# A change to a kernel

A Trainium2 kernel in raw Bass. Each change is traced through the code before it is run; then its result is given, and at the end why.

## The inputs

From the reference program:

~~~python
kernel_name = 'mk_macaron_d1_jaxref_r4_07f131'
~~~

The reference program's inputs, by name, type and shape:

~~~text
L0_attn_x: float32 [4, 1024, 256]
L0_attn_ln1_w: float32 [256]
L0_attn_ln2_w: float32 [256]
L0_attn_wq: float32 [256, 256]
L0_attn_wk: float32 [256, 256]
L0_attn_wv: float32 [256, 256]
L0_attn_wo: float32 [256, 256]
L0_attn_wi: float32 [256, 16]
L0_attn_bi: float32 [16]
L0_attn_wf: float32 [256, 16]
L0_attn_bf: float32 [16]
L0_attn_w_gate: float32 [256, 704]
L0_attn_w_up: float32 [256, 704]
L0_attn_w_down: float32 [704, 256]
L0_ffn_gate_W: float32 [8, 256]
L0_ffn_gate_b: float32 [8]
L0_ffn_wi_W: float32 [1024, 256]
L0_ffn_wi_b: float32 [1024]
L0_ffn_wo_W: float32 [256, 1024]
L0_ffn_wo_b: float32 [256]
L0_ffn_lora_A: float32 [8, 4, 256]
L0_ffn_lora_B: float32 [8, 1024, 4]
~~~

## The kernel

This version passes the check below. Parts that the changes do not touch are left out, as marked.

~~~python
import numpy as np
import concourse.bass as bass
import concourse.mybir as mybir
from concourse.alu_op_type import AluOpType as ALU
P = 128
N_SEQ, SEQ, D = 4, 1024, 256
TILES = 4
BLOCK = TILES * P
BLOCKS = N_SEQ * SEQ // BLOCK
DC = D // P
F = 1024
FT = F // P
E, R = 8, 4
ER = E * R
GW = E + ER
H, HD = 16, 16
# ... lines 17 to 19 left out
IT = -(-I // P)
KI = D + 2 * H
QUAD = 4
NQ = H // QUAD
SLOTS = 6
STACK = SLOTS * HD
# ... lines 26 to 30 left out
class Signal:
    def __init__(self, sem, per, step=1):
        self.sem, self.per, self.step = sem, per, step
# ... lines 34 to 57 stand in the diff
        if steps:
            yield steps
def build(nc, a, out):
    from contextlib import ExitStack
    ctx = ExitStack()
    with ctx:
        def sb(name, shape, dt=F32):
            return ctx.enter_context(nc.sbuf_tensor(name, shape, dt))
        def sig(name, per=1, step=1):
            return Signal(ctx.enter_context(nc.semaphore(name)), per, step)
        ident = sb("ident", [P, P])
# ... lines 69 to 89 left out
        ln2 = sb("ln2", [P, DC])
# ... lines 91 to 109 left out
        fT = narrow[0:H].rearrange("h (j t) -> h j t", j=TILES)
# ... lines 111 to 119 left out
        hn = sb("hn", [P, TILES, D])
        hT_h, hT_l = pair("hT", [P, DC, BLOCK])
# ... lines 122 to 131 left out
        decay = sb("decay", [P, TILES * H + DC * TILES])
# ... lines 133 to 148 left out
        psum = [ctx.enter_context(nc.psum_tensor(f"bank{n}", [P, 512], F32)) for n in range(8)]
        T, U, A = psum[0:2], psum[2:4], psum[4:8]
        parts_d = nc.dram_tensor("parts_scratch", (2, 3, H, HD, BLOCK), BF16).ap()
        f_d = nc.dram_tensor("f_scratch", (TILES, NQ, QUAD * P), F32).ap()
        s_const = sig("const_loaded", 1, 16)
        s_early = [sig(f"early_loaded{n}", 1, 16) for n in range(5)]
        s_early_hi, s_early_lo = sig("early_hi"), sig("early_lo")
        s_late = [sig(f"late_loaded{n}", 1, 16) for n in range(2)]
        s_late_hi, s_late_lo = sig("late_hi"), sig("late_lo")
        s_setup = sig("setup_done")
        n_setup = 7
        s_xin = sig("x_loaded", 1, 16)
        s_xout = sig("x_stored", 1, 16)
        f_stats, f_mean, f_var = sig("f_stats", TILES), sig("f_mean", 6), sig("f_var")
        f_rstd, f_xn, f_xb = sig("f_rstd"), sig("f_xn", TILES), sig("f_xb")
# ... lines 164 to 170 stand in the diff
        a_tr, a_hh, a_hl = sig("a_tr", 2 * DC), sig("a_hh", 2 * DC), sig("a_hl", 2 * DC)
        a_q, a_q32 = sig("a_q", DC), sig("a_q32", DC)
        a_pa, a_r1, a_pb, a_pc = sig("a_pa", 2 * DC), sig("a_r1", 2 * DC), sig("a_pb", 2 * DC), sig("a_pc", 2 * DC)
        a_kv, a_k32, a_g, a_clip = sig("a_kv", 2 * TILES), sig("a_k32", TILES), sig("a_g", TILES), sig("a_clip", TILES)
        a_i, a_tf, a_v, a_f = sig("a_i", TILES), sig("a_tf", TILES), sig("a_v", TILES), sig("a_f", TILES)
        a_kT, a_fT, a_fTs, a_cum = sig("a_kT", DC), sig("a_fT"), sig("a_fTs", 2), sig("a_cum", TILES)
        a_dT, a_dec = sig("a_dT"), sig("a_dec")
        d_parts = sig("d_parts", 2 * 3 * DC, 16)
        d_f = sig("d_f", NQ, 16)
        d_stack = sig("d_stack", 3 * 2 * SLOTS, 16)
        d_fb = [sig(f"d_fb{n}", TILES, 16) for n in range(NQ)]
        a_D, a_S, a_P, a_wv, a_O = (sig(n, TILES * NQ) for n in ("a_D", "a_S", "a_P", "a_wv", "a_O"))
        a_oi, a_t1, a_o, a_den, a_y = sig("a_oi", TILES), sig("a_t1", TILES), sig("a_o", TILES), sig("a_den", 3 * TILES), sig("a_y", TILES)
        a_state, a_cm, a_cb = sig("a_state", TILES), sig("a_cm", TILES), sig("a_cb", 2 * TILES + 2)
        a_yT, a_yh, a_yl, a_wo, a_x2 = (sig(n, TILES) for n in ("a_yT", "a_yh", "a_yl", "a_wo", "a_x2"))
        a_gu, a_th, a_m1, a_m, a_mh, a_ml, a_md = sig("a_gu", 2 * IT), sig("a_th", IT), sig("a_m1", IT), sig("a_m", IT), sig("a_mh", IT), sig("a_ml", IT), sig("a_md", IT)
        a_x3 = sig("a_x3", TILES)
        woT = a["wo"].rearrange("(c p) n -> p c n", p=P)
        half_ft = FT // 2
        early = [(z, a["wi"][0:P], wi_h[:, 0], wi_l[:, 0]), (xc, a["wi"][P:D], wi_h[:, 1], wi_l[:, 1]),
# ... lines 191 to 198 left out
        late = [(rows_of("wq"), wq_h, wq_l, ln1, 1.0), (rows_of("wkv"), wkv_h, wkv_l, ln1, 1.0),
# ... lines 200 to 204 left out
        def late_stage(n):
            hi = late[n][1]
            rows, c, cols = hi.shape
            return arena[0:rows, n % 2, 0:c * cols].rearrange("p (c n) -> p c n", c=c)
        consts = [(ident[:], a["ident"]), (ident4[:], a["ident4"]), (headmask[:], a["headmask"]),
# ... lines 210 to 213 left out
                  (gate_bias[:], a["gate_bias"].partition_broadcast(P)),
                  (ln1[:], a["ln1"]), (ln2[:], a["ln2"])]
        def flat(ap):
# ... lines 217 to 245 stand in the diff
            def load_x(b):
                sp.dma_start(x_in[:], a["x"][bass.ds(b, 1)].rearrange("a j p d -> p (a j) d")).then_inc(s_xin.sem, 16)
            sp.dma_start(x_in[:], a["x"][0].rearrange("j p d -> p j d")).then_inc(s_xin.sem, 16)
            for n, (stage, src, hi, lo) in enumerate(early):
# ... lines 250 to 252 left out
                sp.dma_start(dst, src).then_inc(s_early[n].sem, 16)
                if n == 0:
                    for to, of in consts:
                        sp.dma_start(to, of).then_inc(s_const.sem, 16)
            for n, (src, hi, lo, _, _) in enumerate(late):
                sp.wait_ge(s_late_lo.sem, s_late_lo.at(0, late_count(n - 1) if n > 1 else 0))
                sp.dma_start(late_stage(n), src).then_inc(s_late[n % 2].sem, 16)
# ... lines 260 to 274 stand in the diff
                    sp.wait_ge(sem.sem, sem.at(b, DC * (u + 1)))
                    for m in range(DC):
                        sp.dma_start(parts_d[u, n, m * HH:(m + 1) * HH].rearrange("h e t -> (h e) t"), part[:, m]
# ... lines 278 to 284 stand in the diff
                sp.wait_ge(s_const.sem, s_const.at(len(consts), 0))
                sp.wait_ge(d_parts.sem, value)
                if j:
                    sp.wait_ge(a_S.sem, a_S.at(b, (j - 1) * NQ))
                else:
                    sp.wait_ge(a_S.sem, a_S.at(b - 1, TILES * NQ))
                tokens = slice(j * P, (j + 1 if j else 2) * P)
                to = slice(j % 2 * P, (j % 2 + 1 if j else 2) * P)
                for u, (dst, order) in enumerate(((qs, (0, 0, 1, 1, 0, 2)), (ks, (0, 1, 0, 1, 2, 0)))):
                    for slot, n in enumerate(order):
                        sp.dma_start(dst[slot * HD:(slot + 1) * HD, :, to],
                                     parts_d[u, n, :, :, tokens].rearrange("h e t -> e h t")).then_inc(d_stack.sem, 16)
            def load_f(b, u):
                j, g = divmod(u, NQ)
                value = held(sp, d_f.at(b, NQ))
                sp.wait_ge(s_const.sem, s_const.at(len(consts), 0))
                sp.wait_ge(d_f.sem, value)
                sp.wait_ge(a_P.sem, a_P.at(b, u - NQ + 1))
# ... lines 303 to 320 stand in the diff
            nc.gpsimd.memset(minus_half[:], -0.5).then_inc(s_setup.sem, 1)
            def stats(run, b, first, k):
                if isinstance(run, int) and run == 0:
# ... lines 324 to 326 left out
            def normal(run, b, first, k):
                pool.wait_ge(f_xn.sem, f_xn.at(run, TILES))
                x = x_in if first else x_out
                bias = half_wo_b[:].unsqueeze(1).to_broadcast([P, TILES, D])
                nc.gpsimd.tensor_tensor(x[:], x[:], bias, ALU.add).then_inc(f_xb.sem, 1)
            def tr(run, b, first, k):
# ... lines 333 to 344 left out
            def split(b, u):
                for m in range(DC):
                    n = DC * u + m
                    pool.wait_ge(a_pb.sem, a_pb.at(b, n + 1))
                    nc.gpsimd.tensor_tensor(pc[:, m], r1[:, m], pb[:, m], ALU.subtract).then_inc(a_pc.sem, 1)
            def mix(b, u):
# ... lines 351 to 359 left out
                nc.gpsimd.tensor_tensor(wv[:, heads], vp[:, j, heads], w, ALU.mult).then_inc(a_wv.sem, 1)
            def aln2(b, k):
# ... lines 362 to 365 left out
                nc.gpsimd.tensor_tensor(xc[:], xc[:], z[:], ALU.add).then_inc(a_xx.sem, 1)
            def gu(b, i):
                rows = P if i < IT - 1 else last_rows
                pool.wait_ge(a_mh.sem, a_mh.at(b, i + 1))
                if i > 1:
                    pool.wait_ge(a_md.sem, a_md.at(b, i - 1))
# ... lines 372 to 378 stand in the diff
            nc.scalar.mul(half_wo_b[:], wo_b, 0.5).then_inc(s_setup.sem, 1)
            for n, (stage, src, hi, lo) in enumerate(early):
                act.wait_ge(s_early[n].sem, s_early[n].at(1, 0))
                nc.scalar.copy(flat(hi), flat(stage[0:hi.shape[0]])).then_inc(s_early_hi.sem, 1)
                if lo is None:
                    act.wait_ge(s_early_lo.sem, s_early_lo.at(n + 1, 0))
                    nc.scalar.copy(hi[LS:LS + 1], flat(stage[LS:LS + 1])).then_inc(s_early_hi.sem, 1)
            def late_hi(n):
                src, hi, lo, factors, const = late[n]
# ... lines 388 to 392 left out
            def tr(run, b, first, k):
                for c in range(DC):
                    act.wait_ge(f_tr.sem, f_tr.at(run, c + 1))
                    act.wait_ge(f_up.sem, f_up.at(run - 1, FT))
                    nc.scalar.copy(xT_h[:, c], T[c][:]).then_inc(f_xh.sem, 1)
            def lora(run, b, first, k):
                act.wait_ge(f_uT.sem, f_uT.at(run, 1))
                nc.scalar.copy(u_st[0:2 * ER], T[1][0:2 * ER]).then_inc(f_uh.sem, 1)
                act.wait_ge(f_ul.sem, f_ul.at(run - 1, 1))
                nc.scalar.copy(u_hi.bitcast(F32R), T[1][2 * ER:LS]).then_inc(f_uh.sem, 1)
            def relu(run, b, first, f):
                act.wait_ge(f_up.sem, f_up.at(run, f + 1))
                act.wait_ge(f_dn.sem, f_dn.at(run, f - 1))
                nc.scalar.activation(r_h[:, f % 2], U[f % 2][:], ACT.Relu).then_inc(f_rh.sem, 1)
            def atr(b, k):
# ... lines 408 to 417 stand in the diff
                    act.wait_ge(a_tr.sem, a_tr.at(b, DC + c + 1))
                    act.wait_ge(a_kv.sem, a_kv.at(b, 2 * TILES))
                    nc.scalar.copy(hT_h[:, c], A[c][:]).then_inc(a_hh.sem, 1)
            def q(b, m):
                act.wait_ge(a_q.sem, a_q.at(b, m + 1))
                act.wait_ge(a_oi.sem, a_oi.at(b - 1, TILES))
                nc.scalar.copy(q32[:, m], A[2 + m][:]).then_inc(a_q32.sem, 1)
                act.wait_ge(d_parts.sem, d_parts.at(b - 1, 6 * DC))
                nc.scalar.copy(pa[:, m], A[2 + m][:]).then_inc(a_pa.sem, 1)
                second_part(b, m)
            def second_part(b, n):
                act.wait_ge(a_r1.sem, a_r1.at(b, n + 1))
                nc.scalar.copy(pb[:, n % DC], r1[:, n % DC]).then_inc(a_pb.sem, 1)
            def kv(b, j):
                act.wait_ge(a_kv.sem, a_kv.at(b, 2 * j + 1))
                act.wait_ge(a_state.sem, a_state.at(b - 1, TILES))
                nc.scalar.copy(k32[:, j], A[0][:, 0:D]).then_inc(a_k32.sem, 1)
# ... lines 435 to 438 left out
                nc.scalar.activation(fg[:, j], g32[:, j, H:2 * H], ACT.Tanh, scale=0.5).then_inc(a_tf.sem, 1)
            def kT(b, k):
                act.wait_ge(d_parts.sem, d_parts.at(b, 3 * DC))
# ... lines 442 to 447 stand in the diff
                act.wait_ge(a_fT.sem, a_fT.at(b, 1))
                act.wait_ge(d_f.sem, d_f.at(b - 1, NQ))
                src = A[0][0:H].rearrange("h (j t) -> h j t", j=TILES)
                nc.scalar.copy(fTz[:, :, 1:P], src[:, :, 1:P]).then_inc(a_fTs.sem, 1)
                nc.scalar.copy(fT[:], src).then_inc(a_fTs.sem, 1)
            def dec(b, k):
                act.wait_ge(a_dT.sem, a_dT.at(b, 1))
                act.wait_ge(a_cb.sem, a_cb.at(b, 0))
                nc.scalar.copy(decay[:], A[1][:, 0:TILES * H + DC * TILES]).then_inc(a_dec.sem, 1)
            def yT_(b, j):
                act.wait_ge(a_yT.sem, a_yT.at(b, j + 1))
# ... lines 459 to 462 left out
                nc.scalar.copy(flat(yT_h[:]), A[0][:, 0:D]).then_inc(a_yh.sem, 1)
            def gu(b, i):
                rows = P if i < IT - 1 else last_rows
                act.wait_ge(a_gu.sem, a_gu.at(b, 2 * i + 1))
                nc.scalar.activation(th[:rows], A[2][:rows], ACT.Tanh, scale=0.5).then_inc(a_th.sem, 1)
                act.wait_ge(a_m.sem, a_m.at(b, i + 1))
                if i > 1:
# ... lines 470 to 476 stand in the diff
            v.memset(cb[:], 0.0).then_inc(s_setup.sem, 1)
            v.memset(keep[:], 1.0).then_inc(s_setup.sem, 1)
# ... lines 479 to 481 left out
            def split_early():
                count = 0
                for n, (stage, src, hi, lo) in enumerate(early):
# ... lines 485 to 487 left out
                    if lo is not None:
                        v.tensor_tensor(flat(lo), s, flat(hi).bitcast(F32), ALU.subtract).then_inc(s_early_lo.sem, 1)
                        continue
                    v.tensor_tensor(hi[LS:LS2], s[LS:LS2], hi[LS:LS2].bitcast(F32), ALU.subtract).then_inc(s_early_lo.sem, 1)
                    v.tensor_tensor(hi[ER:2 * ER], s[ER:2 * ER], hi[ER:2 * ER].bitcast(F32), ALU.subtract
                                    ).then_inc(s_early_lo.sem, 1)
            def late_lo(n):
                src, hi, lo, factors, const = late[n]
                dve.wait_ge(s_late[n % 2].sem, s_late[n % 2].at(n // 2 + 1, 0))
                for c in range(hi.shape[1]):
                    dve.wait_ge(s_late_hi.sem, s_late_hi.at(late_count(n) + c + 1, 0))
                    v.scalar_tensor_tensor(lo[:, c], late_stage(n)[:, c], const if factors is None else factors[:, c:c + 1],
                                           hi[:, c].bitcast(F32), ALU.mult, ALU.subtract).then_inc(s_late_lo.sem, 1)
# ... lines 501 to 512 left out
            def stats(run, b, first, k):
# ... lines 514 to 524 left out
            def normal(run, b, first, k):
# ... lines 526 to 531 left out
            def tr(run, b, first, k):
# ... lines 533 to 535 left out
            def gate(run, b, first, k):
# ... lines 537 to 553 left out
                for n in range(3):
                    v.tensor_tensor(u_rep[:, :, n].rearrange("p j (e r) -> p j e r", e=E),
                                    routed[:, :, E:GW].rearrange("p j (e r) -> p j e r", e=E),
                                    onehot[:].unsqueeze(3).to_broadcast([P, TILES, E, R]), ALU.mult).then_inc(f_u.sem, 1)
            def lora(run, b, first, k):
                dve.wait_ge(f_uh.sem, f_uh.at(run, 2))
                v.tensor_tensor(u_st[2 * ER:LS], T[1][2 * ER:LS], u_hi, ALU.subtract).then_inc(f_ul.sem, 1)
            def relu(run, b, first, f):
                dve.wait_ge(f_rh.sem, f_rh.at(run, f + 1))
                dve.wait_ge(f_dn.sem, f_dn.at(run, f - 1))
                v.scalar_tensor_tensor(r_l[:, f % 2], U[f % 2][:], 0.0, r_h[:, f % 2].bitcast(F32), ALU.max, ALU.subtract
                                       ).then_inc(f_rl.sem, 1)
            def fin(run, b, first, k):
                dve.wait_ge(f_dn.sem, f_dn.at(run, FT))
                dve.wait_ge(f_xb.sem, f_xb.at(run, 1))
                if first:
                    dve.wait_ge(a_xc.sem, a_xc.at(b - 1, 1))
# ... lines 571 to 579 stand in the diff
                moments(a_st, a_mv, a_mean, b, 0, 1e-5)
                v.scalar_tensor_tensor(a_sm[:, 0], a_mv[:, 4], 0.25, a_mv[:, 5], ALU.mult, ALU.add).then_inc(a_small.sem, 1)
                v.tensor_scalar(a_sm[:, 5], a_mv[:, 2], 1.0 / D, None, ALU.mult).then_inc(a_small.sem, 1)
                dve.wait_ge(a_small.sem, a_small.at(b, 2))
                v.scalar_tensor_tensor(a_sm[:, 5], a_mv[:, 4], 0.25, a_sm[:, 5], ALU.mult, ALU.add).then_inc(a_small.sem, 1)
            def az(b, k):
                dve.wait_ge(a_pow.sem, a_pow.at(b, 1))
                dve.wait_ge(a_xx.sem, a_xx.at(b - 1, 1))
                v.tensor_tensor(a_sm[:, 3], a_sm[:, 1], a_sm[:, 1], ALU.mult).then_inc(a_small.sem, 1)
                for j in range(TILES):
                    v.tensor_scalar(z[:, j], x_mid[:, j], a_mv[:, 3, j:j + 1], a_sm[:, 1, j:j + 1], ALU.subtract, ALU.mult
                                    ).then_inc(a_z.sem, 1)
                dve.wait_ge(a_small.sem, a_small.at(b, 4))
                v.tensor_tensor(a_sm[:, 3], a_sm[:, 3], a_sm[:, 5], ALU.mult).then_inc(a_small.sem, 1)
                dve.wait_ge(a_small.sem, a_small.at(b, 5))
                v.tensor_scalar(a_sm[:, 0], a_sm[:, 3], 1e-6, None, ALU.add).then_inc(a_small.sem, 1)
            def anormal(b, k):
                dve.wait_ge(a_pow.sem, a_pow.at(b, 2))
                dve.wait_ge(a_tr.sem, a_tr.at(b, 0))
                for j in range(TILES):
                    dve.wait_ge(a_z.sem, a_z.at(b, j + 1))
                    v.tensor_scalar(hn[:, j], z[:, j], a_sm[:, 2, j:j + 1], None, ALU.mult).then_inc(a_h.sem, 1)
# ... lines 602 to 608 stand in the diff
                    v.tensor_tensor(hT_l[:, c], A[c][:], hT_h[:, c].bitcast(F32), ALU.subtract).then_inc(a_hl.sem, 1)
            def q(b, m):
                dve.wait_ge(a_pa.sem, a_pa.at(b, m + 1))
                dve.wait_ge(a_pc.sem, a_pc.at(b, 0))
                v.tensor_tensor(r1[:, m], A[2 + m][:], pa[:, m], ALU.subtract).then_inc(a_r1.sem, 1)
            def kv(b, j):
                dve.wait_ge(a_k32.sem, a_k32.at(b, j + 1))
                dve.wait_ge(a_tf.sem, a_tf.at(b, 0))
                v.tensor_tensor(g32[:, j], A[0][:, D:D + 2 * H], gate_bias[:], ALU.add).then_inc(a_g.sem, 1)
# ... lines 618 to 621 left out
                v.tensor_tensor(vp[:, j, :, 0:HD], A[1][:, 0:D].rearrange("p (h d) -> p h d", h=H),
                                vp[:, j, :, HD:HV].to_broadcast([P, H, HD]), ALU.mult).then_inc(a_v.sem, 1)
                dve.wait_ge(a_tf.sem, a_tf.at(b, j + 1))
                v.tensor_scalar(fg[:, j], fg[:, j], 0.5, 0.5, ALU.mult, ALU.add).then_inc(a_f.sem, 1)
            def kT(b, k):
                for m in range(DC):
                    dve.wait_ge(a_pa.sem, a_pa.at(b, DC + m + 1))
                    dve.wait_ge(a_pc.sem, a_pc.at(b, m + 1))
                    v.tensor_tensor(r1[:, m], A[2 + m][:], pa[:, m], ALU.subtract).then_inc(a_r1.sem, 1)
            def fT_(b, k):
# ... lines 632 to 635 left out
            def scan(b, u):
# ... lines 637 to 639 left out
            def score(b, u):
# ... lines 641 to 646 left out
            def carry(b, j):
# ... lines 648 to 667 left out
            def state(b, j):
# ... lines 669 to 676 left out
                if j == TILES - 1:
                    v.tensor_scalar(flat(cb[:]), flat(cb[:]), keep[:, 0:1], None, ALU.mult).then_inc(a_cb.sem, 1)
                    v.tensor_scalar(keep[:], keep[:], -1.0, 1.0, ALU.mult, ALU.add).then_inc(a_cb.sem, 1)
            def yT_(b, j):
                dve.wait_ge(a_yh.sem, a_yh.at(b, j + 1))
                v.tensor_tensor(flat(yT_l[:]), A[0][:, 0:D], flat(yT_h[:]).bitcast(F32), ALU.subtract).then_inc(a_yl.sem, 1)
            def wo(b, j):
                dve.wait_ge(a_wo.sem, a_wo.at(b, j + 1))
                v.tensor_tensor(z[:, j], A[0][:, D:2 * D], z[:, j], ALU.add).then_inc(a_x2.sem, 1)
                dve.wait_ge(a_x2.sem, a_x2.at(b, j + 1))
                v.bn_stats(a_st[:, j], z[:, j]).then_inc(a_stats.sem, 1)
            def aln2(b, k):
                dve.wait_ge(a_stats.sem, a_stats.at(b, 2 * TILES))
                even, odd = a_st[:, :, 1], a_st[:, :, 4]
                v.tensor_tensor(a_mv[:, 0], even, even, ALU.mult).then_inc(a_mean.sem, 1)
                v.tensor_tensor(a_mv[:, 1], odd, odd, ALU.mult).then_inc(a_mean.sem, 1)
                v.tensor_tensor(a_mv[:, 2], a_st[:, :, 2], a_st[:, :, 5], ALU.add).then_inc(a_mean.sem, 1)
                dve.wait_ge(a_mean.sem, a_mean.at(b, 8))
                v.tensor_tensor(a_mv[:, 3], a_mv[:, 0], a_mv[:, 1], ALU.add).then_inc(a_mean.sem, 1)
                dve.wait_ge(a_mean.sem, a_mean.at(b, 9))
# ... lines 697 to 702 stand in the diff
                for j in range(TILES):
                    v.tensor_scalar(hn[:, j], z[:, j], a_sm[:, 4, j:j + 1], None, ALU.mult).then_inc(a_h.sem, 1)
            def gu(b, i):
# ... lines 706 to 708 left out
                v.scalar_tensor_tensor(gm[:rows], th[:rows], 1.0, A[2][:rows], ALU.add, ALU.mult).then_inc(a_m1.sem, 1)
                dve.wait_ge(a_m1.sem, a_m1.at(b, i + 1))
                dve.wait_ge(a_gu.sem, a_gu.at(b, 2 * i + 2))
                v.tensor_tensor(gm[:rows], A[3][:rows], gm[:rows], ALU.mult).then_inc(a_m.sem, 1)
            def mfin(b, k):
                dve.wait_ge(a_md.sem, a_md.at(b, IT))
                dve.wait_ge(a_xx.sem, a_xx.at(b, 1))
                dve.wait_ge(s_xout.sem, s_xout.at(b, 0))
                for j in range(TILES):
                    v.tensor_tensor(x_out[:, j], A[j // 2][:, (j % 2) * D:(j % 2 + 1) * D], xc[:, j], ALU.add
# ... lines 719 to 729 stand in the diff
                (lh, ll), (rh, rl) = left, right
                nc.tensor.matmul(dst, lh, rh, start=first, stop=False, **more)
                yield
                nc.tensor.matmul(dst, ll, rh, start=False, stop=False, **more)
                yield
                return nc.tensor.matmul(dst, lh, rl, start=False, stop=last, **more)
# ... lines 736 to 742 stand in the diff
                        done = nc.tensor.transpose(T[c][:, j * P:(j + 1) * P], xn[:, j, c * P:(c + 1) * P], ident[:])
                        if j == TILES - 1:
                            done.then_inc(f_tr.sem, 1)
                        yield
            def gate(run, b, first, k):
                pe.wait_ge(f_x32.sem, f_x32.at(run, DC))
                for j in range(TILES):
                    for c in range(DC):
                        done = nc.tensor.matmul(T[0][:, j * GW:(j + 1) * GW], xT[:, c, j * P:(j + 1) * P], route_w[:, c],
# ... lines 752 to 755 left out
            def up(run, b, first, f):
                if isinstance(run, int) and run == 0 and f == 0:
                    pe.wait_ge(s_early_hi.sem, s_early_hi.at(len(early) + 1, 0))
                    pe.wait_ge(s_early_lo.sem, s_early_lo.at(n_early_lo, 0))
                pe.wait_ge(f_rl.sem, f_rl.at(run, f - 1))
# ... lines 761 to 765 left out
            def lora(run, b, first, k):
                pe.wait_ge(f_u.sem, f_u.at(run, 3))
                pe.wait_ge(f_xl.sem, f_xl.at(run, DC))
                for j in range(TILES):
                    done = nc.tensor.transpose(T[1][0:LS, j * P:(j + 1) * P], flat(u_rep[:, j]), ident[:])
                    if j == TILES - 1:
                        done.then_inc(f_uT.sem, 1)
                    yield
            def act_(run, b, first, f):
                pe.wait_ge(f_ul.sem, f_ul.at(run, 1))
                pe.wait_ge(f_uh.sem, f_uh.at(run, 1))
                nc.tensor.matmul(U[f % 2][:], lora_b[0:LS2, f * P:(f + 1) * P], u_st[0:LS2], start=False, stop=True
# ... lines 778 to 783 stand in the diff
                pe.wait_ge(f_rl.sem, f_rl.at(run, f + 1))
                for j in range(TILES):
                    t = slice(j * P, (j + 1) * P)
                    done = yield from product(T[j // 2][:, tiles(j)], (r_h[:, f % 2, t], r_l[:, f % 2, t]), (wo_h[:, f], wo_l[:, f]),
                                              f == 0 and j % 2 == 0, f == FT - 1, skip_group_check=True)
                    if j == TILES - 1:
# ... lines 790 to 800 stand in the diff
            def atr2(b, k):
                pe.wait_ge(a_x2.sem, a_x2.at(b, TILES))
                pe.wait_ge(a_cb.sem, a_cb.at(b, 2 * TILES))
                for c in range(DC):
                    for j in range(TILES):
                        pe.wait_ge(a_h.sem, a_h.at(b, TILES + j + 1))
                        done = nc.tensor.transpose(A[c][:, j * P:(j + 1) * P], hn[:, j, c * P:(c + 1) * P], ident[:])
                        if j == TILES - 1:
                            done.then_inc(a_tr.sem, 1)
                        yield
            def q(b, m):
                if isinstance(b, int) and b == 0 and m == 0:
                    pe.wait_ge(s_late_lo.sem, s_late_lo.at(late_count(len(late)), 0))
                pe.wait_ge(a_m.sem, a_m.at(b - 1, IT))
                cols = slice(m * P, (m + 1) * P)
                for c in range(DC):
                    pe.wait_ge(a_hl.sem, a_hl.at(b, c + 1))
                    done = yield from product(A[2 + m][:], (wq_h[:, c, cols], wq_l[:, c, cols]), (hT_h[:, c], hT_l[:, c]),
                                              c == 0, c == DC - 1)
                    if c == DC - 1:
# ... lines 821 to 831 stand in the diff
                    for c in range(DC):
                        done = yield from product(A[n][:, 0:hi_col - lo_col], (hT_h[:, c, t], hT_l[:, c, t]),
                                                  (wkv_h[:, c, lo_col:hi_col], wkv_l[:, c, lo_col:hi_col]), c == 0, c == DC - 1)
                        if c == DC - 1:
                            done.then_inc(a_kv.sem, 1)
                        yield
            def kT(b, k):
                pe.wait_ge(a_k32.sem, a_k32.at(b, TILES))
                for m in range(DC):
                    pe.wait_ge(a_r1.sem, a_r1.at(b, m + 1))
                    for j in range(TILES):
                        done = nc.tensor.transpose(A[2 + m][:, j * P:(j + 1) * P], k32[:, j, m * P:(m + 1) * P], ident[:])
                        if j == TILES - 1:
                            done.then_inc(a_kT.sem, 1)
                        yield
            def fT_(b, k):
                pe.wait_ge(a_f.sem, a_f.at(b, TILES))
                pe.wait_ge(a_g.sem, a_g.at(b, TILES))
                for j in range(TILES):
                    done = nc.tensor.transpose(A[0][0:H, j * P:(j + 1) * P], fg[:, j], ident[:])
                    if j == TILES - 1:
                        done.then_inc(a_fT.sem, 1)
                    yield
            def dec(b, k):
                value = held(pe, a_cum.at(b, TILES))
# ... lines 857 to 868 left out
            def score(b, u):
                j, g = divmod(u, NQ)
                pe.wait_ge(d_stack.sem, d_stack.at(b, 2 * SLOTS * max(j, 1)))
# ... lines 872 to 876 left out
                for n in range(QUAD):
# ... lines 878 to 881 left out
                    yield
            def mix(b, u):
# ... lines 884 to 889 left out
                for n in range(QUAD):
                    h = QUAD * g + n
                    done = nc.tensor.matmul(A[0][:, h * HV:(h + 1) * HV], pt[:, u % 2, n * P:(n + 1) * P], vp[:, j, h],
# ... lines 893 to 899 stand in the diff
                pe.wait_ge(a_cb.sem, a_cb.at(b, 2 * j))
                t = slice(j * P, (j + 1) * P)
                for m in range(DC):
# ... lines 903 to 905 left out
                    yield
            def state(b, j):
# ... lines 908 to 915 left out
            def yT_(b, j):
                pe.wait_ge(a_y.sem, a_y.at(b, j + 1))
                pe.wait_ge(a_o.sem, a_o.at(b, j + 1))
                for c in range(DC):
                    done = nc.tensor.transpose(A[0][:, c * P:(c + 1) * P], y[:, j % 2, c * P:(c + 1) * P], ident[:])
                    if c == DC - 1:
                        done.then_inc(a_yT.sem, 1)
                    yield
            def wo(b, j):
# ... lines 925 to 930 left out
            def gu(b, i):
# ... lines 932 to 945 left out
            def mdown(b, i):
# ... lines 947 to 962 left out
def kernel(**inputs):
# ... lines 964 to 966 left out
    att = lambda name: g["L0_attn_" + name]
    ffn = lambda name: g["L0_ffn_" + name]
    cat = np.concatenate
    lora = ffn("lora_B").transpose(0, 2, 1).reshape(ER, F)
    bias = ffn("wi_b")[None]
    head = np.arange(P) // HD
    arrays = {
# ... lines 974 to 981 left out
        "ident": np.eye(P, dtype=np.float32), "ident4": np.tile(np.eye(P, dtype=np.float32), (1, QUAD)),
# ... lines 983 to 993 left out
~~~

## The check

Each version is built for the chip and then run in the instruction-level simulator with its race detector on. The run must end, and the outputs must be finite and agree with the reference within bounds. A version can fail by a data race, a semaphore race, a deadlock, NaN or inf, wrong values, a read of memory that it has not written, or a refusal by the build. The simulator fills memory that was never written with NaN and refuses most reads of bytes that still belong to an earlier tile.

## Change 1, to the kernel above

~~~diff
--- before.py
+++ after.py
@@ -34,24 +34,23 @@
     def at(self, run, count):
         value = (run * self.per + count) * self.step
         return max(value, 0) if isinstance(value, int) else value
-def iteration(ffn2, att, ffn1, ffn2_next):
-    present = {"2": ffn2, "a": att, "1": ffn1, "n": ffn2_next, "m": ffn1}
+def iteration(ffn1, ffn2, att, ffn1_next, att_next):
+    present = {"1": ffn1, "2": ffn2, "a": att, "n": ffn1_next, "m": att_next}
     order = """
-        1 load; 2 normal; a kv 0; a kv 1; 2 tr; a kv 2; 2 up 0; a kv 3; 2 up 1 & 2 gate; a kT; a fT; 2 lora; a decay;
-        2 act 0; 2 act 1; 2 up 2; 2 down 0; 2 act 2; a copy; 2 up 3; 2 down 1; 2 act 3; a stack 0; 2 down 2; 1 stats; a scan 0; a scan 1;
-        2 up 4; 2 act 4; 1 normal; a score 0; a score 1; a scan 2; a scan 3; a carry 0;
-        a mix 0 & 2 down 3; a score 2; a mix 1 & 2 up 5; 2 act 5; a score 3; a stack 2; a mix 2 & 2 down 4; a scan 4;
-        a mix 3 & 2 up 6; a sum 0; a state 0; 2 act 6; a score 4; a scan 5; 2 down 5; a score 5; a yT 0; 2 up 7; 2 act 7; a wo 0;
-        a carry 1; a scan 6;
-        a mix 4 & 2 down 6; a score 6; a scan 7; a mix 5 & 2 down 7; 2 fin; a score 7; a stack 3; a mix 6; a scan 8; a mix 7;
-        a sum 1; a state 1; a score 8; 1 tr; a yT 1; a scan 9; a score 9; 1 up 0; a wo 1; a carry 2; 1 up 1; a scan 10;
-        a mix 8 & 1 gate; a score 10; a scan 11; a mix 9; a score 11; a mix 10; a scan 12; 1 lora;
-        a mix 11; a sum 2; a state 2; 1 act 0; 1 act 1; a score 12; 1 up 2; a yT 2; a scan 13; a score 13; 1 down 0; 1 act 2; a wo 2;
-        a carry 3; a scan 14; 1 up 3; a mix 12 & 1 down 1; a score 14; 1 act 3; a scan 15; a mix 13 & 1 up 4; a score 15;
-        a mix 14 & 1 down 2; 1 act 4; a mix 15 & 1 up 5; a sum 3; a state 3; 1 down 3; 1 act 5; a yT 3; 1 up 6; a wo 3; 1 down 4;
-        a ln2; 1 act 6; 1 up 7; 1 down 5; a tr2; 1 act 7; 1 down 6; 1 down 7; 1 fin;
-        a gu 0; a gu 1; m stats; a mdown 0; a gu 2; m z; a mdown 1; a gu 3; m normal; a mdown 2; a gu 4; a mdown 3; a gu 5; m tr;
-        a mdown 4; m q 0; a mdown 5; m q 1; a mfin; n stats"""
+        a kv 0; 1 up 3; a kv 1; 1 down 1; 1 act 3; a kv 2; 1 up 4; a kv 3; 1 down 2; 1 act 4; a fT; a kT; 1 up 5; a k2; a copy;
+        1 down 3; 1 act 5; a decay; 2 stats; 1 up 6; 2 normal; 1 down 4; 1 act 6; 1 up 7; a stack 0; 1 down 5; 1 act 7; a scan 0; a scan 1;
+        a score 0; a score 1; a scan 2; a scan 3; a carry 0;
+        a mix 0 & 1 down 6; a score 2; a mix 1 & 1 down 7; 1 fin; a score 3; a stack 2; a scan 4; a mix 2; a mix 3; n load;
+        a sum 0; a state 0; 2 tr; a score 4; a scan 5; a score 5; a yT 0; 2 up 0; a wo 0; a carry 1; 2 up 1; a scan 6;
+        a mix 4 & 2 gate; a score 6; a scan 7; a mix 5; a score 7; a stack 3; a mix 6; a scan 8; 2 lora; a mix 7;
+        a sum 1; a state 1; 2 act 0; 2 act 1; a score 8; 2 up 2; a yT 1; a scan 9; a score 9; 2 down 0; 2 act 2; a wo 1; a carry 2;
+        a scan 10; a mix 8 & 2 up 3; a score 10; a scan 11; a mix 9 & 2 down 1; 2 act 3; a score 11; a mix 10 & 2 up 4;
+        a scan 12; a mix 11; a sum 2; a state 2; n stats; a score 12; 2 down 2; 2 act 4; a yT 2; n normal; a scan 13; a score 13; 2 up 5;
+        a wo 2; a carry 3; a scan 14; a mix 12 & 2 down 3; 2 act 5; a score 14; a scan 15; a mix 13 & 2 up 6; a score 15;
+        a mix 14; a mix 15; a sum 3; a state 3; 2 down 4; 2 act 6; a yT 3; 2 up 7; a wo 3; a ln2; 2 down 5; 2 act 7; a normal2; 2 down 6; a tr2;
+        2 down 7; 2 fin; a gu 0; n tr; a gu 1; n up 0; a mdown 0; n up 1 & n gate; a gu 2; m stats; a mdown 1; n lora; a gu 3; m z;
+        n act 0; n act 1; a mdown 2; m normal; a gu 4; a mdown 3; a gu 5; m tr; a mdown 4; m q 0; n up 2; a mdown 5; a mfin;
+        m q 1; n down 0; n act 2"""
     for group in order.split(";"):
         steps = [step.split() for step in group.split("&")]
         steps = [(stage, name, int(k[0]) if k else 0) for stage, name, *k in steps if present[stage]]
@@ -164,7 +163,8 @@
         f_tr, f_x32, f_xh, f_xl = sig("f_tr", DC), sig("f_x32", DC), sig("f_xh", DC), sig("f_xl", DC)
         f_route, f_sel, f_u = sig("f_route"), sig("f_sel", 6), sig("f_u", 3)
         f_uT, f_uh, f_ul = sig("f_uT"), sig("f_uh", 2), sig("f_ul")
-        f_up, f_rh, f_rl, f_dn, f_y = sig("f_up", FT), sig("f_rh", FT), sig("f_rl", FT), sig("f_dn", FT), sig("f_y", TILES)
+        f_up, f_rh, f_rl, f_dn = sig("f_up", FT), sig("f_rh", FT), sig("f_rl", FT), sig("f_dn", FT)
+        f_mid, f_out = sig("f_mid", TILES), sig("f_out", TILES)
         a_stats, a_mean, a_small = sig("a_stats", 2 * TILES), sig("a_mean", 11), sig("a_small", 7)
         a_pow = sig("a_pow", 3)
         a_z, a_h, a_xc, a_xx = sig("a_z", TILES), sig("a_h", 2 * TILES), sig("a_xc"), sig("a_xx")
@@ -217,29 +217,29 @@
             return ap.rearrange("p a b -> p (a b)") if len(ap.shape) == 3 else ap
         def held(engine, value):
             return value if isinstance(value, int) else engine.snap(value)
-        def ffn1_run(b):
-            return 0 if isinstance(b, int) and b == 0 else b * 2 - 1
         def schedule(engine, steps):
-            def play(t, run2, att, run1, run_next):
-                runs = {"1": (run1, t, True), "2": (run2, t - 2, False), "n": (run_next, t - 1, False), "a": (att,), "m": (t,)}
-                for group in iteration(run2 is not None, att is not None, run1 is not None, run_next is not None):
+            ended = object()
+            def play(t, run1, run2, run_next):
+                att = not isinstance(t, int) or 1 <= t <= BLOCKS
+                runs = {"1": (run1, t, True), "2": (run2, t - 2, False), "n": (run_next, t + 1, True),
+                        "a": (t - 1,), "m": (t,)}
+                for group in iteration(run1 is not None, run2 is not None, att, run_next is not None, run1 is not None):
                     named = [(steps.get(("a_" if stage in "am" else "f_") + name), stage, k) for stage, name, k in group]
                     running = [step(*runs[stage], k) for step, stage, k in named if step]
                     while running:
                         running = [step for step in running if step is not None and next(step, ended) is not ended]
-                    if t is first and group[0][:2] == ("1", "normal") and "setup" in steps:
-                        steps["setup"]()
-                    if t is first and group[0][:2] == ("1", "act") and group[0][2] < len(late) and "late" in steps:
+                    if isinstance(t, int) and t == -1 and group[0][1] == "normal" and "early" in steps:
+                        steps["early"]()
+                    if isinstance(t, int) and t == 0 and group[0][1] == "down" and group[0][2] < len(late) and "late" in steps:
                         steps["late"](group[0][2])
-            ended = object()
-            first = 0
-            play(first, None, None, 0, None)
-            first = None
-            play(1, None, 0, 1, 2)
-            with engine.Fori(2, BLOCKS) as t:
-                play(t, t * 2 - 2, t - 1, t * 2 - 1, t * 2)
-            play(BLOCKS, 2 * BLOCKS - 2, BLOCKS - 1, None, 2 * BLOCKS - 1)
-            play(BLOCKS + 1, 2 * BLOCKS - 1, None, None, None)
+            play(-1, None, None, 0)
+            play(0, 0, None, 1)
+            play(1, 1, None, 2)
+            with engine.Fori(2, BLOCKS - 1) as t:
+                play(t, t * 2 - 2, t * 2 - 1, t * 2)
+            play(BLOCKS - 1, 2 * BLOCKS - 4, 2 * BLOCKS - 3, None)
+            play(BLOCKS, None, 2 * BLOCKS - 2, None)
+            play(BLOCKS + 1, None, 2 * BLOCKS - 1, None)
         block = ctx.enter_context(nc.Block())
         @block.sync
         def _(sp):
@@ -260,15 +260,15 @@
             def load(run, b, first, k):
                 if isinstance(b, int) and b == 0:
                     return
-                value = held(sp, f_y.at(ffn1_run(b - 1), TILES))
+                value = held(sp, f_mid.at(b - 1, TILES))
                 sp.wait_ge(s_const.sem, s_const.at(len(consts), 0))
-                sp.wait_ge(f_y.sem, value)
+                sp.wait_ge(f_mid.sem, value)
                 load_x(b)
             def fin(run, b, first, k):
                 if not first:
-                    value = held(sp, f_y.at(run, TILES))
+                    value = held(sp, f_out.at(b, TILES))
                     sp.wait_ge(s_const.sem, s_const.at(len(consts), 0))
-                    sp.wait_ge(f_y.sem, value)
+                    sp.wait_ge(f_out.sem, value)
                     sp.dma_start(out[bass.ds(b, 1)].rearrange("a j p d -> p (a j) d"), x_out[:]).then_inc(s_xout.sem, 16)
             def store_parts(b, u):
                 for n, (sem, part) in enumerate(((a_pa, pa), (a_pb, pb), (a_pc, pc))):
@@ -278,7 +278,6 @@
                                      ).then_inc(d_parts.sem, 16)
             def q(b, m):
                 if m == DC - 1:
-                    sp.wait_ge(d_stack.sem, d_stack.at(b - 1, 3 * 2 * SLOTS))
                     store_parts(b, 0)
             def load_stack(b, j):
                 value = held(sp, d_parts.at(b, 2 * 3 * DC))
@@ -303,18 +302,19 @@
                 sp.wait_ge(a_wv.sem, a_wv.at(b, u - NQ + 1))
                 sp.dma_start(dm[:, g], f_d[j, g].partition_broadcast(P)).then_inc(d_fb[g].sem, 16)
             def fT_(b, k):
-                store_parts(b, 1)
                 sp.wait_ge(a_fTs.sem, a_fTs.at(b, 1))
                 for g in range(NQ):
                     sp.wait_ge(d_fb[g].sem, d_fb[g].at(b - 1, TILES))
                 for g in range(NQ):
                     sp.dma_start(f_d[:, g].rearrange("j (h t) -> h j t", h=QUAD), fTz[QUAD * g:QUAD * (g + 1)]).then_inc(d_f.sem, 16)
+            def k2(b, k):
+                store_parts(b, 1)
                 for u in range(NQ):
                     load_f(b, u)
             def mix(b, u):
                 if u + NQ < TILES * NQ:
                     load_f(b, u + NQ)
-            schedule(sp, {"f_load": load, "f_fin": fin, "a_q": q, "a_fT": fT_, "a_stack": load_stack, "a_mix": mix})
+            schedule(sp, {"f_load": load, "f_fin": fin, "a_q": q, "a_fT": fT_, "a_k2": k2, "a_stack": load_stack, "a_mix": mix})
             sp.wait_ge(s_xout.sem, s_xout.at(BLOCKS, 0))
         @block.gpsimd
         def _(pool):
@@ -372,7 +372,7 @@
                 nc.gpsimd.tensor_tensor(m_l[:rows, i % 2], gm[:rows], m_h[:rows, i % 2].bitcast(F32), ALU.subtract
                                         ).then_inc(a_ml.sem, 1)
             schedule(pool, {"f_stats": stats, "f_normal": normal, "f_tr": tr, "a_stats": astats, "a_z": az, "a_q": lambda b, m: split(b, 0) if m else None,
-                            "a_kT": lambda b, k: split(b, 1), "a_mix": mix, "a_ln2": aln2, "a_gu": gu})
+                            "a_k2": lambda b, k: split(b, 1), "a_mix": mix, "a_ln2": aln2, "a_gu": gu})
         @block.scalar
         def _(act):
             act.wait_ge(s_const.sem, s_const.at(len(consts), 0))
@@ -408,10 +408,10 @@
                 for c in range(DC):
                     act.wait_ge(a_tr.sem, a_tr.at(b, c + 1))
                     act.wait_ge(a_gu.sem, a_gu.at(b - 1, 2 * IT))
-                    nc.scalar.copy(hT_h[:, c], U[c][:]).then_inc(a_hh.sem, 1)
+                    nc.scalar.copy(hT_h[:, c], T[c][:]).then_inc(a_hh.sem, 1)
             def acopy(b, k):
                 act.wait_ge(a_x3.sem, a_x3.at(b - 1, TILES))
-                act.wait_ge(f_y.sem, f_y.at(ffn1_run(b), TILES))
+                act.wait_ge(f_mid.sem, f_mid.at(b, TILES))
                 nc.scalar.copy(xc[:], x_mid[:]).then_inc(a_xc.sem, 1)
             def atr2(b, k):
                 for c in range(DC):
@@ -442,6 +442,7 @@
                 for m in range(DC):
                     act.wait_ge(a_kT.sem, a_kT.at(b, m + 1))
                     nc.scalar.copy(pa[:, m], A[2 + m][:]).then_inc(a_pa.sem, 1)
+            def k2(b, k):
                 for m in range(DC):
                     second_part(b, DC + m)
             def fT_(b, k):
@@ -470,7 +471,7 @@
                     act.wait_ge(a_md.sem, a_md.at(b, i - 1))
                 nc.scalar.copy(m_h[:rows, i % 2], gm[:rows]).then_inc(a_mh.sem, 1)
             schedule(act, {"late": late_hi, "f_tr": tr, "a_copy": acopy, "f_lora": lora, "f_act": relu, "a_tr": atr, "a_q": q, "a_kv": kv, "a_kT": kT,
-                           "a_fT": fT_, "a_decay": dec, "a_yT": yT_, "a_tr2": atr2, "a_gu": gu})
+                           "a_k2": k2, "a_fT": fT_, "a_decay": dec, "a_yT": yT_, "a_tr2": atr2, "a_gu": gu})
         @block.vector
         def _(dve):
             v = nc.vector
@@ -571,9 +572,9 @@
                 x, to = (x_in, x_mid) if first else (x_out, x_out)
                 for j in range(TILES):
                     v.scalar_tensor_tensor(to[:, j], T[j // 2][:, (j % 2) * D:(j % 2 + 1) * D], 0.5, x[:, j],
-                                           ALU.mult, ALU.add).then_inc(f_y.sem, 1)
+                                           ALU.mult, ALU.add).then_inc((f_mid if first else f_out).sem, 1)
             def astats(b, k):
-                dve.wait_ge(f_y.sem, f_y.at(ffn1_run(b), TILES))
+                dve.wait_ge(f_mid.sem, f_mid.at(b, TILES))
                 for j in range(TILES):
                     v.bn_stats(a_st[:, j], x_mid[:, j]).then_inc(a_stats.sem, 1)
                 dve.wait_ge(a_stats.sem, a_stats.at(b, TILES))
@@ -602,7 +603,7 @@
             def atr(b, k):
                 for c in range(DC):
                     dve.wait_ge(a_hh.sem, a_hh.at(b, c + 1))
-                    v.tensor_tensor(hT_l[:, c], U[c][:], hT_h[:, c].bitcast(F32), ALU.subtract).then_inc(a_hl.sem, 1)
+                    v.tensor_tensor(hT_l[:, c], T[c][:], hT_h[:, c].bitcast(F32), ALU.subtract).then_inc(a_hl.sem, 1)
             def atr2(b, k):
                 for c in range(DC):
                     dve.wait_ge(a_hh.sem, a_hh.at(b, DC + c + 1))
@@ -697,6 +698,7 @@
                 v.tensor_scalar(a_mv[:, 5], a_mv[:, 2], 1.0 / D, 1e-6, ALU.mult, ALU.add).then_inc(a_mean.sem, 1)
                 dve.wait_ge(a_mean.sem, a_mean.at(b, 11))
                 v.scalar_tensor_tensor(a_sm[:, 3], a_mv[:, 3], 0.5, a_mv[:, 5], ALU.mult, ALU.add).then_inc(a_small.sem, 1)
+            def normal2(b, k):
                 dve.wait_ge(a_pow.sem, a_pow.at(b, 3))
                 dve.wait_ge(a_tr.sem, a_tr.at(b, DC))
                 dve.wait_ge(a_pc.sem, a_pc.at(b, 2 * DC))
@@ -719,11 +721,11 @@
                                     ).then_inc(a_x3.sem, 1)
             dve.wait_ge(s_setup.sem, s_setup.at(n_setup, 0))
             dve.wait_ge(s_const.sem, s_const.at(len(consts), 0))
-            schedule(dve, {"setup": split_early, "late": late_lo, "f_stats": stats, "f_normal": normal, "f_tr": tr, "f_gate": gate, "f_lora": lora,
+            schedule(dve, {"early": split_early, "late": late_lo, "f_stats": stats, "f_normal": normal, "f_tr": tr, "f_gate": gate, "f_lora": lora,
                            "f_act": relu, "f_fin": fin, "a_stats": astats, "a_z": az, "a_normal": anormal, "a_tr": atr, "a_q": q, "a_kv": kv, "a_kT": kT, "a_fT": fT_,
                            "a_scan": scan, "a_score": score, "a_carry": carry, "a_sum": sum_, "a_state": state, "a_yT": yT_,
                            "a_wo": wo, "a_ln2": aln2,
-                           "a_tr2": atr2, "a_gu": gu, "a_mfin": mfin})
+                           "a_normal2": normal2, "a_tr2": atr2, "a_gu": gu, "a_mfin": mfin})
         @block.tensor
         def _(pe):
             def product(dst, left, right, first=True, last=True, **more):
@@ -736,7 +738,12 @@
             def tiles(j):
                 return slice((j % 2) * D, (j % 2 + 1) * D)
             def tr(run, b, first, k):
-                pe.wait_ge(f_y.sem, f_y.at(run - 1, TILES))
+                if first:
+                    pe.wait_ge(f_mid.sem, f_mid.at(b - 1, TILES))
+                    pe.wait_ge(f_out.sem, f_out.at(b - 3, TILES))
+                else:
+                    pe.wait_ge(f_mid.sem, f_mid.at(min(b + 2, BLOCKS - 1) if isinstance(b, int) else b + 2, TILES))
+                    pe.wait_ge(f_out.sem, f_out.at(b - 1, TILES))
                 for c in range(DC):
                     for j in range(TILES):
                         pe.wait_ge(f_xn.sem, f_xn.at(run, j + 1))
@@ -778,6 +785,8 @@
                                  ).then_inc(f_up.sem, 1)
                 yield
             def down(run, b, first, f):
+                if f == 0 and first:
+                    pe.wait_ge(a_hl.sem, a_hl.at(b - 1, DC))
                 if f == 0:
                     pe.wait_ge(f_u.sem, f_u.at(run, 3))
                     pe.wait_ge(f_ul.sem, f_ul.at(run, 1))
@@ -790,11 +799,12 @@
                         done.then_inc(f_dn.sem, 1)
                     yield
             def atr(b, k):
-                pe.wait_ge(f_rl.sem, f_rl.at(ffn1_run(b), FT))
+                pe.wait_ge(f_mid.sem, f_mid.at(b, TILES))
+                pe.wait_ge(f_out.sem, f_out.at(b - 2, TILES))
                 pe.wait_ge(a_h.sem, a_h.at(b, TILES))
                 for c in range(DC):
                     for j in range(TILES):
-                        done = nc.tensor.transpose(U[c][:, j * P:(j + 1) * P], hn[:, j, c * P:(c + 1) * P], ident[:])
+                        done = nc.tensor.transpose(T[c][:, j * P:(j + 1) * P], hn[:, j, c * P:(c + 1) * P], ident[:])
                         if j == TILES - 1:
                             done.then_inc(a_tr.sem, 1)
                         yield
@@ -821,11 +831,11 @@
                         done.then_inc(a_q.sem, 1)
                     yield
             def kv(b, j):
-                if j == 0:
-                    pe.wait_ge(a_x3.sem, a_x3.at(b - 1, TILES))
                 pe.wait_ge(a_g.sem, a_g.at(b, j))
                 t = slice(j * P, (j + 1) * P)
                 for n, (lo_col, hi_col) in enumerate(((0, KI), (KI, KI + D))):
+                    if j == 0:
+                        pe.wait_ge(a_x3.sem, a_x3.at(b - 1, 2 * (n + 1)))
                     if n:
                         pe.wait_ge(a_v.sem, a_v.at(b, j))
                         pe.wait_ge(a_hl.sem, a_hl.at(b, DC))
@@ -893,7 +903,8 @@
                                             start=True, stop=True)
                     if n == QUAD - 1:
                         done.then_inc(a_O.sem, 1)
-                    yield
+                    for _ in range(3):
+                        yield
             def carry(b, j):
                 if j == 0:
                     pe.wait_ge(a_dec.sem, a_dec.at(b, 1))
~~~

### Trace

1. Hunks, in order.
 - `iteration`: `n` now stands for the next FFN1 run, and a new `order` string; an FFN1 run now starts as `n` in one play and ends as `1` in the next.
 - Signals: `f_y` becomes `f_mid` and `f_out`, TILES per block each.
 - `schedule`: new `play` calls, and new hooks that place `early` and `late`.
 - SP: `load`, `fin` use the new signals; the `d_stack` wait in `q` goes; `store_parts(b, 1)` and the first `load_f` move to `k2`.
 - Pool: `split(b, 1)` moves to `a_k2`.
 - ACT: `atr` reads T instead of U; `acopy` waits `f_mid`; second parts move to `k2`.
 - DVE: `fin`, `astats`, `atr` follow; `normal2` is cut out of `aln2`.
 - PE: waits of `tr`, `down`, `atr`, `kv`; two more yields in `mix`.

2. Run numbers. BLOCKS = 4*1024/512 = 8. `play(-1, None, None, 0)` starts run 0, block 0. `play(0, 0, None, 1)` ends it and starts run 1, block 1. `play(1, 1, None, 2)` starts run 2, block 2. In the loop at t=2: run1 = 2, block 2; run2 = 3, block 0; next = 4, block 3. At t=6: 10, 11 and 12, with next block 7. `play(7, 12, 13, None)`, `play(8, None, 14, None)`, `play(9, None, 15, None)` end blocks 7 and 5, then 6, then 7. Sixteen runs, each issued once, in ascending order. Attention runs for t=1..8, blocks 0..7. `ended` is set before any `play`. The numbering agrees.

3. FFN1 pieces. In play -1 the `n` steps are load, stats, normal, tr, up 0, up 1, gate, lora, act 0, act 1, up 2, down 0, act 2. Play 0 resumes with `1 up 3; ... 1 down 1; 1 act 3`. No piece is lost or doubled.

4. The early hook: `t == -1 and group[0][1] == "normal"`. With run1 None and att false, only `n normal` matches, so `split_early` is emitted once. PE's `up` waits for `s_early_lo` at run 0, f 0, and `n up 0` comes later in that play. This hook sits well.

5. The late hook: `t == 0 and group[0][1] == "down" and group[0][2] < len(late)` calls `steps["late"](group[0][2])`. In play 0 the present stages are `1`, `n` and `m`; `2` and `a` are filtered out. Which `down` groups remain, and in what order? `1 down 1`, `1 down 2`, `1 down 3`, `1 down 4`, `1 down 5`, then `1 down 6` and `1 down 7` (their `a mix` partners are gone), and at the very end `n down 0`. The `2 down` groups are absent, and `mdown` is another name. Run 0's own `down 0` was in play -1, where t is not 0. So late index 0, the `wq` weights, is handled last, after index 1 and up. Does the rest tolerate that order?

6. SP issues late loads in index order in its prologue: index 0 and 1 without a real wait, index 2 after `sp.wait_ge(s_late_lo.sem, s_late_lo.at(0, late_count(n - 1) if n > 1 else 0))`, which is `late_count(1)`. The body of `late_count` is left out; its uses make it the number of chunks before an index. `wq_h[:, c]` runs c over DC = 2, so `late_count(1)` is 2.

7. First trip, after `1 down 1`. ACT runs `late_hi(1)`; its inner lines are left out, but DVE counts one increment per chunk, and `wkv_h[:, c]` has 2 chunks, so `s_late_hi` reaches 2. DVE runs `late_lo(1)`: `s_late[1]` at 16 is met, then `dve.wait_ge(s_late_hi.sem, s_late_hi.at(late_count(n) + c + 1, 0))` asks for 2+0+1 = 3. The value is 2. DVE stops here.

8. Can ACT supply the third increment? Its next late call is `late_hi(2)`, after `1 down 2`. Index 2 shares `s_late[0]`, and needs the second load there (32). That load waits in SP for `s_late_lo` at 2. `s_late_lo` is 0, since DVE's first `late_lo` is the one that is stuck. SP has not even entered its schedule. Between these calls ACT only does `1 act 3`, which gives `s_late_hi` nothing. If the unseen wait of `late_hi` is laxer than assumed, the next step still holds.

9. A second closure without the unseen lines. PE's `q` at b=0, m=0 waits `s_late_lo.at(late_count(len(late)), 0)`, every chunk, the two of index 0 included. `m q 0` comes before `n down 0` in `order`. ACT's `q` for m=0 stands before its `late_hi(0)` and waits `a_q`, which PE gives only after that wait. DVE's `q` in turn waits `a_pa` from ACT. So PE waits on index 0, and index 0 waits on PE. The cycle is complete even if everything before were let through.

10. Does the standstill reach all the work? DVE's relu for f=3 is behind `late_lo(1)`, so `f_rl` stays at 3. PE's `1 down 3` waits `f_rl.at(0, 4)`. PE stops, then Pool and SP have nothing to go on. `1 fin` of block 0 is never reached and nothing is stored.

11. Remaining places. x_mid: `fin` of block t waits `a_xc.at(t-1, 1)`, and `a copy` is earlier in play t. x_in: `n load` waits `f_mid` of the block before, given by `1 fin` just above it. Both close.

12. T banks for `atr`. At `m tr` PE has already passed `act_`, which waited `f_ul`, so T[1] was read; `atr` itself waits for `f_mid` and `f_out`. `n down 0` with first waits `a_hl.at(b - 1, DC)`, b-1 = t, the block just transposed, so it does not overwrite T under the DVE read. In play -1 that value is negative and clamps to 0.

13. The removed `d_stack` wait. Could block b's `store_parts(b, 0)` overwrite `parts_d` under block b-1's stack loads? PE's `score` for j=3 waits for 2*6*3 = 36 of those loads, and the store waits for `a_pa`, which follows `a_q` from a later PE instruction. Ordered. In `kv`, A[0] waits for `a_x3` 2 (its tiles 0 and 1), A[1] for 4: matched to `A[j // 2]`.

14. Weighing. The dataflow of the new pipeline looks sound in the printed lines; the late hook does not. It takes the `down` index as the late index, while play 0 starts at `down 1`. DVE then waits for 3 of 2 increments, SP waits for DVE, ACT waits for SP, on any schedule and early in the run. No earlier race was found in play -1. Forecast: the run stops in a deadlock in play 0.

Verdict before the run: it deadlocks (chance of passing: 3 in 100).

### Result

The version deadlocked.

~~~text
DeadlockException: Deadlock detected!
simulate(): machine quiescent with 11 timeline(s) still parked — deadlock:
  Core 0: DVE waits for ACT, ACT waits for SP, SP waits for DVE.
  The program has branches, so an instruction said to be still to come may never run.
  Core 0: DVE is stuck at I-2420 (TensorScalarPtr, kernel.py:500): late_hi (Sem110) is 2 and must be >= 3. ACT I-1437 (Activation, kernel.py:391) would add 1, but ACT is stuck at it; 11 more instructions would add to it.
  Core 0: ACT is stuck at I-1437 (Activation, kernel.py:391): late_loaded0 (Sem108) is 16 and must be >= 32. SP I-74 (DMACopy, kernel.py:259) would add 16, but SP is stuck at it; 2 more instructions would add to it.
  Core 0: SP is stuck at I-74 (DMACopy, kernel.py:259): late_lo (Sem111) is 0 and must be >= 2. DVE I-2420 (TensorScalarPtr, kernel.py:500) would add 1, but DVE is stuck at it; 13 more instructions would add to it.
  Core 0: PL is stuck at I-814 (TensorTensor, kernel.py:326): f_var (Sem117) is 1 and must be >= 2. DVE I-2486 (TensorScalarPtr, kern
~~~

## Trying a fix

Steps 5 to 8 already found it: play 0 opens at `1 down 1`, so late index 1 comes first. The message agrees: `late_hi` is 2 where DVE needs 3, `late_loaded0` is 16 where ACT needs 32, and `late_lo` is 0 where SP needs 2.

~~~diff
--- before.py
+++ after.py
@@ -224,5 +224,5 @@
                 runs = {"1": (run1, t, True), "2": (run2, t - 2, False), "n": (run_next, t + 1, True),
                         "a": (t - 1,), "m": (t,)}
-                for group in iteration(run1 is not None, run2 is not None, att, run_next is not None, run1 is not None):
+                for place, group in enumerate(iteration(run1 is not None, run2 is not None, att, run_next is not None, run1 is not None)):
                     named = [(steps.get(("a_" if stage in "am" else "f_") + name), stage, k) for stage, name, k in group]
                     running = [step(*runs[stage], k) for step, stage, k in named if step]
@@ -231,6 +231,6 @@
                     if isinstance(t, int) and t == -1 and group[0][1] == "normal" and "early" in steps:
                         steps["early"]()
-                    if isinstance(t, int) and t == 0 and group[0][1] == "down" and group[0][2] < len(late) and "late" in steps:
-                        steps["late"](group[0][2])
+                    if isinstance(t, int) and t == 0 and place < len(late) and "late" in steps:
+                        steps["late"](place)
             play(-1, None, None, 0)
             play(0, 0, None, 1)
~~~

The late index is now the position of the group within play 0, so ACT and DVE take 0, 1, 2 and on, as SP loads them. All are issued before `m q 0`, which closes the second cycle of step 9 too. They need only SP's prologue and constants. The remaining risk is that the steady pipeline, which never ran, holds a race or a circular wait, perhaps in left-out waits. The printed waits look sound, so a pass is likelier than not. Chance of passing: 76 in 100.

The patched version passed the check.

The run confirms that ascending late calls free play 0, and that the rest of the pipeline passes in the simulator; it was not run on a chip. The patch cures the fault and adds no wait. It gives up one late call per `down`: the calls now follow consecutive groups. The try's "play 0 opens at `1 down 1`" is false: the first group is `1 up 3`, and `1 down 1` is the first `down`. The try's "They need only SP's prologue and constants" is too narrow: ACT, DVE and SP also wait for one another's late steps through `s_late`, `s_late_hi` and `s_late_lo`, which ascending calls can satisfy.

## Why change 1 failed

The deciding rule is in the code: `late_count(n)` makes the counts cumulative, and SP loads in index order, so the late calls must ascend from 0. Before the change the hook was keyed on the FFN1 `act` index in the first play, which held the whole of run 0 and so began at `1 act 0`.

A chip would hang too: the waits are the program's own, and the Trainium skill's page on debugging hangs lists unsatisfiable semaphore waits as a cause.

The trace in hindsight. The forecast was right, and by the real cause. Step 5 found the late index order, and steps 6 to 8 followed it to the printed values.

Step 10 is false in "PE's `1 down 3` waits `f_rl.at(0, 4)`. PE stops": `1 up 5` comes earlier in `order` and already waits `f_rl.at(run, f - 1)`, which is 4, while `f_rl` is 3. PE halts there at the latest. Its "then Pool and SP have nothing to go on" is false as a consequence of PE's halt: by the message both wait for DVE directly, SP still in its prologue.

Steps 6 and 7 inferred the left-out `late_count` and the inner lines of `late_hi`; the message bears out the count of 2 chunks, and step 8's wait of ACT on the second load. Step 9's separate cycle through `m q 0` was not reached by the failing run. The patched version's pass agrees with steps 11 to 13, in the simulator only.

To carry over. When a software pipeline moves the start of a run into an earlier play, list by hand the order in which each hook keyed on a stage index then fires, and compare it with the cumulative semaphore counts its body waits for.
